# A change to a kernel

A Trainium2 kernel in raw Bass. Each change is traced through the code before it is run; then its result is given, and at the end why.

## The inputs

From the reference program:

~~~python
kernel_name = 'mk_seq_preln_d2_jaxref_r8_9f075a'
~~~

The reference program's inputs, by name, type and shape:

~~~text
L0_attn_x: float32 [1, 1024, 512]
L0_attn_Wqkv: float32 [512, 384]
L0_attn_bqkv: float32 [384]
L0_attn_Wo: float32 [128, 512]
L0_attn_bo: float32 [512]
L0_ffn_w1: float32 [1792, 512]
L0_ffn_mean_w1: float32 [1792, 512]
L0_ffn_w2: float32 [512, 1792]
L0_ffn_mean_w2: float32 [512, 1792]
L0_ffn_w3: float32 [1792, 512]
L0_ffn_mean_w3: float32 [1792, 512]
L1_attn_q_a_w: float32 [512, 192]
L1_attn_q_a_norm_w: float32 [192]
L1_attn_q_b_w: float32 [192, 6144]
L1_attn_kv_a_w: float32 [512, 128]
L1_attn_kv_a_norm_w: float32 [64]
L1_attn_kv_b_w: float32 [64, 8192]
L1_attn_o_w: float32 [4096, 512]
L1_attn_idx_wq_w: float32 [512, 2048]
L1_attn_idx_wk_w: float32 [512, 128]
L1_attn_idx_weights_w: float32 [512, 16]
L1_ffn_lora_A: float32 [8, 16, 512]
L1_ffn_lora_B: float32 [8, 512, 16]
L1_ffn_W: float32 [512, 512]
L1_ffn_bias: float32 [512]
L1_ffn_lora_weights: float32 [8]
~~~

## The kernel

This version passes the check below. Parts that the changes do not touch are left out, as marked.

~~~python
from contextlib import ExitStack
import numpy as np
import concourse.bass as bass
from concourse import mybir
F32 = mybir.dt.float32
F32R = mybir.dt.float32r
BF16 = mybir.dt.bfloat16
I8 = mybir.dt.int8
ALU = mybir.AluOpType
ACT = mybir.ActivationFunctionType
AXX = mybir.AxisListType.X
P = 128
S = 1024
HID = 512
NT = S // P
NK = HID // P
D0 = 128
INTER = 1792
NI = INTER // P
HEADS, NOPE, ROPE, VD = 32, 128, 64, 128
QKD = NOPE + ROPE
QR, KR = 192, 64
IDXH, IDXD, TOPK = 16, 128, 128
PAIRS = HEADS // 2
LATW = QR + KR + ROPE + IDXH
LORA_N, LORA_R, LORA_SCALE = 8, 16, 2.0
EPS = 1e-5
BIG = 1.0e30
FUTURE = -3.0e38
TAKEN = -3.3e38
LIFT, SHRINK = 3.2e38, 1.0e-8
WCHUNKS = 2 * NI + 16
RING = []
for _c in range(WCHUNKS):
    _slot = _c % 4
    _users = [_n for _n in range(_c) if RING[_n][0] == _slot]
    RING.append((_slot, _users[-1] if _users else None, len(_users)))
DOWN_CHUNKS = {0: 2, 1: 3, 2: 3, 3: 3, 4: 3, 5: 2}
W2_FROM = NI // 2
TRI = [P * (t * (t + 1) // 2) for t in range(NT + 1)]
# ... lines 41 to 46 stand in the diff
              "P8 F0 F1 P9 F2 F3 P10 P11 M0 P12 L0 M1 P13 L1 M2 P14 L2 P15 M3 L3".split()]
TAIL_ACT = {8: "F0 F1", 9: "F2 F3", 11: "E0 E1", 12: "R0 E2", 13: "R1 E3", 14: "R2"}
LAT_AT = 9
def ds(start, size):
    return bass.ds(start, size)
def items(order):
    return [(step[0], int(step[1:])) for step in order.split()]
ATT_PE = items("S0 S1 V0 V1 V2 V3 Z0 S2 V4 V5 V6 V7 T0 S3 T1 S4 T2 S5 T3 S6 O0 T4 S7 Y0 Y1 T5 Y2 T6 Y3 T7 O1 "
               "Y4 Y5 Y6 Y7")
ATT_ACT = items("C1 S0 S1 C2 V0 C1 S2 C2 V1 T0 C1 T1 S3 C1 T2 S4 C1 T3 S5 C2 S6 C2 O0 T4 C1 S7 C1 T5 C2 T6 C2 T7 O1")
ATT_DVE = items("S0 S1 V0 B0 S2 V1 T0 S3 T1 S4 T2 S5 T3 S6 O0 T4 S7 Y0 Y1 T5 Y2 T6 Y3 T7 O1 Y4 Y5 Y6 Y7")
FIRST_CHUNKS = {3: 4, 7: 2}
ADD_AT = {16: 0, 20: 4}
PE_ORDER = """T9 Q0+ S11 T10 V0 S12 T11 Q1+ T12 S13 T13 V1 T14 S14 T15 S15 T16 T17 V2 S0+ T18 T19 S1+ Q2+ T20 T21 S2+ S3+
    T22 T23 Q3+ S4+ T0+ V3 T1+ T2+ S5+ S6+ T3+ S7+ Y0 Y1 T4+ T5+ Y2 S8+ S9+ T6+ T7+ Y3 S10+ T8+"""
DVE_ORDER = """C4 S10 T8 Q0+ T9 T10 S11 T11 V0 S12 T12 C5 S13 Q1+ C6 T13 V1 T14 S14 T15 S15 T16 T17 C7 S0+ T18 T19 S1+ V2
    T20 T21 S2+ C0+ S3+ T22 T23 Q2+ C1+ T0+ Q3+ S4+ V3 T1+ S5+ S6+ C2+ S7+ T2+ T3+ C3+ Y0 T4+ Y1 T5+ Y2 S8+ T6+
    T7+ S9+ Y3"""
ACT_ORDER = """T10 T11 V0 T12 R0+ S11 S12 S13 T13 V1 T14 T15 S14 T16 T17 S15 T18 V2 T19 R1+ T20 T21 S0+ S1+ T22 W0 T23 S2+
    S3+ T0+ V3 T1+ R2+ W1 S4+ S5+ T2+ S6+ T3+ S7+ T4+ R3+ T5+ T6+ S8+ T7+ S9+ T8+ S10+ T9+"""
POOL_ORDER = """S8 S9 G0+ S10 S11 S12 R0+ G1+ S13 S14 S15 R1+ S0+ S1+ W0 S2+ G2+ S3+ W1 G3+ S4+ S5+ R2+ S6+ R3+ S7+"""
LAST_PE = """T9 S11 T10 V0 S12 T11 T12 S13 T13 V1 T14 S14 T15 S15 T16 T17 V2 T18 T19 A0 T20 A1 T21 A3 T22 T23 A2
    B0 B1 B2 B3 V3"""
# ... lines 70 to 74 left out
    for step in order.split():
# ... lines 76 to 94 left out
def build(nc, x_in, wqkv, bqkv, wo, bo, w1, m1, w2, m2, w3, m3, qa, qan, qb, kva, kvan, kvb, ow,
          iwq, iwk, iww, lA, lB, lW, lbias, lcoef, cos_q, sin_q, cos_k, sin_k, out,
          wq_d, wuvo_d, wfin_d):
    ctx = ExitStack()
    with ctx:
        def sem(name):
            return ctx.enter_context(nc.semaphore(name))
        def sbin(scope, name, shape, dt=F32):
            return scope.enter_context(nc.sbuf_tensor(name, shape, dt))
        def sb(name, shape, dt=F32):
            return sbin(ctx, name, shape, dt)
        x = sb("x", [P, NT * HID])
# ... lines 107 to 118 left out
        row_bc = sb("row_bc", [P, HID])
        n_scope = ExitStack()
        xn_t = sbin(n_scope, "xn_t", [P, 2, HID])
        n_scope.close()
        oT = sb("oT", [P, 2, HID], F32R)
# ... lines 124 to 126 left out
        w_scope = ExitStack()
        base = [sbin(w_scope, f"base{m}", [P, NI * 512]) for m in range(2)]
        q_scope = ExitStack()
        attn_raw = sbin(q_scope, "attn_raw", [P, NK * 3 * D0 + HID])
        bo_bc = sbin(q_scope, "bo_bc", [P, HID])
# ... lines 132 to 136 left out
        q_scope.close()
# ... lines 138 to 141 left out
        a_scope = ExitStack()
# ... lines 143 to 147 left out
        wo_h = sbin(a_scope, "wo_h", [P, HID], F32R)
        wo_l = sbin(a_scope, "wo_l", [P, HID], F32R)
# ... lines 150 to 152 left out
        a_scope.close()
        f_scope = ExitStack()
# ... lines 155 to 161 left out
        f_scope.close()
        xn1 = p0[:, 0:2, :].rearrange("p a s -> p (a s)").rearrange("p (t n) -> p t n", t=4)
        weff2 = (weff[:, 2, :], p0[:, 2, 0:512])
        w_scope.close()
        l_scope = ExitStack()
# ... lines 167 to 172 left out
        i_scope = ExitStack()
        iw = sbin(i_scope, "iw", [P, NT, IDXH])
# ... lines 175 to 184 left out
        t_scope = ExitStack()
        wlat_h = sbin(t_scope, "wlat_h", [P, NK, LATW], F32R)
        wlat_l = sbin(t_scope, "wlat_l", [P, NK, LATW], F32R)
        wlat_raw = sbin(t_scope, "wlat_raw", [P, NK, LATW])
        lat = sbin(t_scope, "lat", [P, NT, LATW])
        latn = sbin(t_scope, "latn", [P, NT, 384])
        lat_sq = sbin(t_scope, "lat_sq", [P, NT, QR])
        norm_bc = sbin(t_scope, "norm_bc", [P, QR + KR])
        cosk = sbin(t_scope, "cosk", [P, NT, ROPE // 2])
        sink = sbin(t_scope, "sink", [P, NT, ROPE // 2])
        rope_t = sbin(t_scope, "rope_t", [P, 2, NT, ROPE // 2])
        t_scope.close()
        r_scope = ExitStack()
        qb_raw = sbin(r_scope, "qb_raw", [P, 2, 2, 2 * QKD])
        kvb_raw = sbin(r_scope, "kvb_raw", [KR, 2, 512])
        ow_raw = (sbin(r_scope, "ow_raw", [P, 2, HID])[:], xn_t[:])
        qbT = sbin(r_scope, "qbT", [P, 2, QR])
        kvbT = sbin(r_scope, "kvbT", [P, 4, KR])
        pr_out = sbin(r_scope, "pr_out", [P, 2, 512 + HID])
        pr_hl = sbin(r_scope, "pr_hl", [P, 2, 512 + HID], F32R)
        lA_sb = sbin(r_scope, "lA_sb", [P, HID])
        lB_sb = sbin(r_scope, "lB_sb", [P, NK, P])
        lBT = sbin(r_scope, "lBT", [P, HID])
# ... lines 208 to 215 stand in the diff
        i_scope.close()
        h_scope = ExitStack()
        wq_h = sbin(h_scope, "wq_h", [P, 2, 2, 256], F32R)
        wq_l = sbin(h_scope, "wq_l", [P, 2, 2, 256], F32R)
        rop = sbin(h_scope, "rop", [P, 2, 2, 512])
        qc_h0 = sbin(h_scope, "qc_h0", [P, 2, S], F32R)
        qc_l0 = sbin(h_scope, "qc_l0", [P, 2, S], F32R)
        wuvo_h = sbin(h_scope, "wuvo_h", [P, 2, HID], F32R)
        wuvo_l = sbin(h_scope, "wuvo_l", [P, 2, HID], F32R)
        qc_h = [qc_h0, sbin(h_scope, "qc_h1", [P, 2, S], F32R)]
        qc_l = [qc_l0, sbin(h_scope, "qc_l1", [P, 2, S], F32R)]
        pm = sbin(h_scope, "pm", [P, 4, S])
        smx = sbin(h_scope, "smx", [P, 48])
        pTa_h = sbin(h_scope, "pTa_h", [P, 4, 512], F32R)
        pTa_l = sbin(h_scope, "pTa_l", [P, 4, 512], F32R)
        ol_f = sbin(h_scope, "ol_f", [P, 2, 512])
        ol_h = sbin(h_scope, "ol_h", [P, 2, S], F32R)
        ol_l = sbin(h_scope, "ol_l", [P, 2, S], F32R)
        wfin_h, wfin_l = (t[:].rearrange("p a s -> p (a s)").rearrange("p (k n) -> p k n", k=NK)
                          for t in (qc_h[0], qc_l[0]))
        h_scope.close()
        l_scope.close()
        def sems(prefix, names):
            return [sem(prefix + n) for n in names.split()]
        ld_a, ld_l, ld_e = sems("ld_", "a l e")
        ld_x = sems("ld_x", "0 1")
        ix_slot = sems("ix_", "ld0 ld1 ld2")
        ld_w = sems("ld_w", "0 1 2 3")
        consts, phase, st_out = sem("consts"), sem("phase"), sem("st_out")
        ln_xn, ln_tr, ln_hi, ln_lo = sems("ln_", "xn tr hi lo")
        rs_v, rs_s = sems("rs_", "v s")
        at_rv, at_rs, at_w, at_proj, at_q, at_qkv, at_vhi, at_v, at_b = sems("at_", "rv rs w proj q qkv vhi v b")
        at_wo, at_bv, at_z, at_zb = sems("at_", "wo bv z zb")
        at_s, at_max, at_exp, at_tr, at_hi, at_lo = sems("at_", "s max exp tr hi lo")
        at_o, at_ohi, at_ot, at_y, at_x = sems("at_", "o ohi ot y x")
        wt_d, wt_abs, wt_tot = sems("wt_", "d abs tot")
        ff_we, ff_tr, ff_hi, ff_lo = sems("ff_", "we tr hi lo")
        ff_we2, ff_tr2, ff_w2 = sems("ff_", "we2 tr2 w2")
        ff_gate, ff_up, ff_silu, ff_mul = sems("ff_", "gate up silu mul")
        fd_whi, fd_w, fd_hhi, fd_h, fd_mm, ff_y, ff_x = sems("fd_", "whi w hhi h mm y x")
        lt_ld, lt_w, lt_mm, lt_ev, lt_norm, lt_tr, lt_hi, lt_lo = sems("lt_", "ld w mm ev norm tr hi lo")
# ... lines 257 to 262 stand in the diff
        pr_st = sems("pr_st", "0 1")
        pr_pe = sem("pr_pe")
        hd_ldq, hd_ldu = sems("hd_ldq", "0 1"), sems("hd_ldu", "0 1")
        hd_go, hd_wz, hd_q, hd_ev, hd_mc, hd_rc, hd_rot, hd_qhi, hd_qlo = sems("hd_", "go wz q ev mc rc rot qhi qlo")
        hd_s, hd_max, hd_exp, hd_rec, hd_p, hd_tr, hd_hi, hd_lo = sems("hd_", "s max exp rec p tr hi lo")
        hd_o, hd_ocp, hd_of, hd_ohi, hd_olo, hd_y, hd_x = sems("hd_", "o ocp of ohi olo y x")
        en_ld, en_tb, en_bt, en_mm, en_f, en_hi, en_lo, en_st = sems("en_", "ld tb bt mm f hi lo st")
        en_rs, hd_last, en_bias, en_y, en_o, en_c = sems("en_", "rs last bias y o c")
        block = ctx.enter_context(nc.Block())
        def reach(e, signal, count):
            if count > 0:
                e.wait_ge(signal, count)
        def meet(e, n):
            e.drain().then_inc(phase, 1)
            e.wait_ge(phase, 5 * n)
        def f(ap):
            return ap.bitcast(F32)
        def mm3(pe, dst, lh, ll, rh, rl, start, stop):
            pe.matmul(dst, lh, rl, start=start, stop=False)
            pe.matmul(dst, ll, rh, start=False, stop=False)
            return pe.matmul(dst, lh, rh, start=False, stop=stop)
        def tile(t):
            return slice(t * P, (t + 1) * P)
        def xt(t):
            return x[:, t * HID:(t + 1) * HID]
# ... lines 288 to 290 left out
        def index_tiles(step):
            phase, head = divmod(step, IDXH)
            tiles = INDEX_TILES[phase]
            first = IDXH * sum(map(len, INDEX_TILES[:phase])) + head * len(tiles)
# ... lines 295 to 297 left out
        def score(n, t):
            return two_banks(score_bank(n), (t + 1) * P)
        def slot_free(n):
            return n - 3 if n < 48 else max(48, n - 1)
        def acc_of(t):
            return acc[:, TRI[t] - P:TRI[t + 1] - P]
# ... lines 304 to 327 left out
        def _(sp):
# ... lines 329 to 335 left out
            sp.dma_start(bo_bc[:], row(bo, HID)).then_inc(ld_a, 16)
            pairs = ((w1, m1), (w3, m3), (w2, m2))
            for chunk in range(WCHUNKS):
# ... lines 339 to 344 left out
                else:
                    c = slice((s % 4) * 448, (s % 4) * 448 + 448)
# ... lines 347 to 357 left out
            for a, w, src in ((0, QR, qa), (QR, KR + ROPE, kva), (QR + KR + ROPE, IDXH, iww)):
# ... lines 359 to 361 left out
            def load_index(step):
# ... lines 363 to 366 left out
                sp.dma_start(iwq_raw[:, step % 3],
                             iwq.rearrange("(k p) n -> p k n", p=P)[:, :, ds(step % IDXH * IDXD, IDXD)])\
# ... lines 369 to 387 left out
            def load_final(part):
                if part < NK:
                    sp.dma_start(lB_sb[:, part, :].rearrange("p (n r) -> p n r", n=LORA_N),
                                 lB[:, tile(part), :].rearrange("n p r -> p n r")).then_inc(en_ld, 16)
                elif part < NK + LORA_N:
                    n = part - NK
                    sp.dma_start(lc_col[n * LORA_R:(n + 1) * LORA_R, :], row(lcoef[n:n + 1], 1, LORA_R)).then_inc(en_ld, 16)
                elif part == NK + LORA_N:
                    sp.dma_start(lA_sb[:], lA.rearrange("n r d -> (n r) d")).then_inc(en_ld, 16)
                elif part == NK + LORA_N + 1:
                    sp.dma_start(lW_sb[:], lW.rearrange("(k p) n -> p k n", p=P)).then_inc(en_ld, 16)
            def store_pair(j):
                sp.wait_ge(pr_sp, j + 1)
                part = f(pr_buf[j % 2])
                sp.dma_start(wq_d[:, 0:P, ds(j * 256, 256)].rearrange("m p n -> p m n"), part[:, :, 0:256])\
                    .then_inc(pr_st[j % 2], 16)
                sp.dma_start(wq_d[:, P:QR, ds(j * 256, 256)].rearrange("m p n -> p m n"),
                             part[0:QR - P, :, 256:512]).then_inc(pr_st[j % 2], 16)
                sp.dma_start(wuvo_d[:, ds(j * P, P), :].rearrange("m p n -> p m n"), part[:, :, 512:1024])\
                    .then_inc(pr_st[j % 2], 16)
            def load_wq(pair):
                cols, slot = ds(pair * 256, 256), pair % 2
                for m, dst in enumerate((wq_h, wq_l)):
                    sp.dma_start(f(dst[:, slot, 0, :]), wq_d[m, 0:P, cols]).then_inc(hd_ldq[slot], 16)
                    sp.dma_start(f(dst[0:KR, slot, 1, :]), wq_d[m, P:QR, cols]).then_inc(hd_ldq[slot], 16)
                sp.dma_start(f(wq_h[KR:P, slot, 1, :]), wq_d[0, P:QR, cols]).then_inc(hd_ldq[slot], 16)
            def load_wuvo(pair):
                for m, dst in enumerate((wuvo_h, wuvo_l)):
                    sp.dma_start(f(dst[:, pair % 2, :]), wuvo_d[m, ds(pair * P, P), :]).then_inc(hd_ldu[pair % 2], 16)
            for step in range(2, STEPS + 8):
                if step < STEPS:
                    load_index(step)
                if step == 19:
                    sp.wait_ge(lt_lo, NT)
                    load_pair(0)
                    load_pair(1)
                if step - 4 in PAIR_AT:
                    load_pair(PAIR_AT[step - 4] + 2)
                if step - 8 in PAIR_AT:
                    store_pair(PAIR_AT[step - 8])
                if step >= 24:
                    load_final(step - 24)
# ... lines 430 to 435 stand in the diff
                if j + 2 < PAIRS:
                    load_pair(j + 2)
                if j > LATER:
                    store_pair(j - 1)
                if j == LATER + 2:
                    sp.wait_ge(en_lo, NK)
                    for m, src in enumerate((wfin_h, wfin_l)):
                        sp.dma_start(wfin_d[m], f(src).rearrange("p k n -> p (k n)")).then_inc(en_st, 16)
            store_pair(PAIRS - 1)
            sp.wait_ge(tk_mask, 5)
            load_wuvo(0)
            for m in range(2):
                sp.wait_ge(pr_st[m], 48 * PAIRS // 2)
            sp.wait_ge(en_st, 32)
            sp.drain().then_inc(hd_go, 1)
            for pair in range(1, PAIRS):
                if pair + 1 < PAIRS:
                    sp.wait_ge(hd_q, 4 * pair)
                    load_wq(pair + 1)
                if pair >= 2:
                    sp.wait_ge(hd_y, 4 * pair)
                load_wuvo(pair)
            sp.wait_ge(hd_s, 16 * (PAIRS - 1))
            for m, dst in enumerate((wfin_h, wfin_l)):
                sp.dma_start(f(dst).rearrange("p k n -> p (k n)"), wfin_d[m]).then_inc(ld_e, 16)
            sp.dma_start(row_bc[:], row(lbias, HID)).then_inc(ld_e, 16)
# ... lines 462 to 466 left out
        def _(pool):
# ... lines 468 to 482 left out
            def output_weights():
                pool.tensor_copy(wo_h[:], attn_raw[:, NK * 3 * D0:])
                pool.tensor_scalar(bv_f[:], ones[:], bq_col[:, 2:3], 0.0, ALU.mult, ALU.add)
# ... lines 486 to 490 left out
            def bias_rows(first):
                pool.wait_ge(at_zb, 1)
                for t in range(first, first + 4):
                    pool.tensor_tensor(xt(t), xt(t), bo_bc[:], ALU.add)
# ... lines 495 to 501 left out
                    output_weights()
                if chunk in ADD_AT:
                    bias_rows(ADD_AT[chunk])
                pool.wait_ge(ld_w[RING[chunk][0]], 32 * (RING[chunk][2] + 1))
                pool.tensor_tensor(slot, slot, base[m][:, s * width:(s + 1) * width], ALU.subtract).then_inc(wt_d, 1)
            pool.wait_ge(lt_ld, 48)
            pool.tensor_copy(wlat_h[:], wlat_raw[:])
            pool.drain()
            pool.tensor_tensor(wlat_l[:], wlat_raw[:], f(wlat_h[:]), ALU.subtract).then_inc(lt_w, 1)
            pool.wait_ge(ik_ld, 16)
            pool.tensor_copy(iwq_h[:, 1], iwq_raw[:, 2])
            pool.drain()
            pool.tensor_tensor(iwq_l[:, 1], iwq_raw[:, 2], f(iwq_h[:, 1]), ALU.subtract).then_inc(ik_w, 1)
            pool.memset(mbias[:, 0:P], 0.0)
            pool.drain()
            pool.affine_select(out=mbias[:, 0:P], in_=mbias[:, 0:P], compare_op=ALU.is_ge, fill=BIG, base=0,
                               pattern=[[-1, P]], channel_multiplier=1).then_inc(ix_mask, 1)
            def index_weights_lo(step):
                pool.wait_ge(ix_wh, step + 1)
                pool.tensor_tensor(iwq_l[:, step % 2], iwq_raw[:, step % 3], f(iwq_h[:, step % 2]),
                                   ALU.subtract).then_inc(ix_w, 1)
            def drop_later(phase):
                pool.wait_ge(ix_acc, (48, 80, 112)[phase])
                for t in INDEX_TILES[phase]:
# ... lines 526 to 531 stand in the diff
                pool.tensor_tensor(iqT_l[:, step % 2, 0:hi - lo], iq_f[:, step % 2, 0:hi - lo],
                                   f(iqT_h[:, step % 2, 0:hi - lo]), ALU.subtract).then_inc(ix_qlo, 1)
            def lat_rotate(o):
                kp = lat[:, :, QR + KR:QR + KR + ROPE].rearrange("p t (i two) -> p t i two", two=2)
                kt = latn[:, :, 256:384].rearrange("p t (a b c) -> p t a b c", a=2, b=2)
                pool.tensor_tensor(rope_t[:, 0], kp[:, :, :, o], cosk[:], ALU.mult)
                pool.tensor_tensor(rope_t[:, 1], kp[:, :, :, 1 - o], sink[:], ALU.mult)
                pool.drain()
                pool.tensor_tensor(kt[:, :, o, 0, :], rope_t[:, 0], rope_t[:, 1], ALU.add if o else ALU.subtract)\
                    .then_inc(lt_rot, 1)
                pool.drain()
            def lat_values():
                lv = latn[:, :, 256:384].rearrange("p t (a b c) -> p t a b c", a=2, b=2)[:, :, :, 1, :]
                vt = v3[:].rearrange("p t (m a c) -> p t m a c", m=3, a=2)
                pool.wait_ge(lt_norm, 1)
                pool.tensor_copy(vt[:, :, 0], lv)
                pool.tensor_copy(vt[:, :, 2], lv)
                pool.drain()
                pool.tensor_tensor(vt[:, :, 1], lv, f(vt[:, :, 0]), ALU.subtract).then_inc(lt_v, 1)
            def topk_mask(phase):
                for k, t in enumerate(INDEX_TILES[phase]):
                    pool.wait_ge(tk_rep, (45, 78)[phase] + k + 1)
                    pool.tensor_scalar(mbias[:, TRI[t]:TRI[t + 1]], acc_of(t), TAKEN, BIG, ALU.is_gt, ALU.mult)\
                        .then_inc(tk_mask, 1)
# ... lines 556 to 558 left out
                    .then_inc(pr_sp, 1)
            for step in range(3):
                index_weights_lo(step)
            index_lo(0)
            for step in range(STEPS):
                if step + 1 < STEPS:
                    index_lo(step + 1)
                if step + 3 < STEPS:
                    index_weights_lo(step + 3)
                if step in (IDXH, 2 * IDXH):
                    drop_later(step // IDXH - 1)
                if step == 1:
                    pool.wait_ge(lt_ev, NT)
                    pool.wait_ge(ld_l, 16 * 6)
                    lat_rotate(0)
                elif step == 3:
                    lat_rotate(1)
                elif step == 10:
                    lat_values()
                elif step == 18:
                    pool.wait_ge(lt_lo, NT)
                    pool.memset(pr_out[:], 0.0).then_inc(pr_z, 1)
                elif step == 33:
# ... lines 582 to 587 stand in the diff
            pool.wait_ge(hd_wz, 1)
            topk_mask(1)
            def rotate_add(p, i):
                pool.wait_ge(hd_rc, 4 * p + i + 1)
                pool.tensor_tensor(rop[:, i % 2, 0, :], rop[:, i % 2, 0, :], rop[:, i % 2, 1, :], ALU.add)\
                    .then_inc(hd_rot, 1)
            def rotate_lo(p, i):
                h, n = divmod(i, 2)
                c = slice(512 * n, 512 * n + 512)
                pool.wait_ge(hd_qhi, 4 * p + i + 1)
                pool.tensor_tensor(qc_l[p % 2][:, h, c], rop[:, i % 2, 0, :], f(qc_h[p % 2][:, h, c]),
                                   ALU.subtract).then_inc(hd_qlo, 1)
            for kind, i in TAIL_ORDER:
                if kind == "P":
                    split_pair(i)
                elif kind == "F":
                    pool.wait_ge(en_hi, i + 1)
                    pool.tensor_tensor(wfin_l[:, i, :], wf[i % 2], f(wfin_h[:, i, :]), ALU.subtract).then_inc(en_lo, 1)
                elif kind == "M":
                    c = slice(512 * (i % 2), 512 * (i % 2) + 512)
                    pool.wait_ge(hd_ev, i + 1)
                    pool.tensor_tensor(rop[:, i % 2, 0, :], rop[:, i % 2, 0, :], cosq[:, c], ALU.mult).then_inc(hd_mc, 1)
                    pool.tensor_tensor(rop[:, i % 2, 1, :], rop[:, i % 2, 1, :], sinq[:, c], ALU.mult).then_inc(hd_rc, 1)
# ... lines 611 to 616 left out
            def sum_lo(p, i):
                c = slice(512 * i, 512 * i + 512)
# ... lines 619 to 621 left out
            def head_period(period):
                for kind, i, p in steps(LAST_POOL if period == PAIRS - 1 else POOL_ORDER, period):
                    if kind == "S":
                        w = (i % NT + 1) * P
                        pool.wait_ge(hd_rec, 8 * p + i // 2 + 1)
                        pool.tensor_scalar(pm[:, i % 4, 0:w], pm[:, i % 4, 0:w], smx[:, 32 + i:33 + i], 0.0,
                                           ALU.mult, ALU.add).then_inc(hd_p, 1)
# ... lines 629 to 636 left out
            def last_scale(t):
                pool.wait_ge(en_rs, 1)
                pool.wait_ge(ln_tr, NT * 3 + t - 1)
                pool.tensor_scalar(norm_buf(3, t), xt(t), mv[:, t, 0:1], rs_out[:, t:t + 1],
                                   ALU.subtract, ALU.mult).then_inc(ln_xn, 1)
            def last_bias(t):
                pool.wait_ge(ln_xn, NT * 3 + t + 1)
                pool.tensor_tensor(xt(t), xt(t), row_bc[:], ALU.add).then_inc(en_bias, 1)
# ... lines 645 to 653 left out
        def _(act):
            COPY = ACT.Copy
            def sqrt(k, n, first=0):
                c = slice(first, first + n)
# ... lines 658 to 673 left out
            for half in range(2):
                act.wait_ge(at_rv, half + 1)
                c = slice(4 * half, 4 * half + 4)
# ... lines 677 to 762 left out
                reach(act, ix_q, step - 1)
                act.activation(iwq_h[:, step % 2], iwq_raw[:, step % 3], COPY).then_inc(ix_wh, 1)
            for step in NORM_EVICT.split():
                t = int(step[1:] or 0)
                if step[0] == "T":
                    act.wait_ge(ln_tr, NT * 2 + t + 1)
                    act.activation(xn_h[:, :, tile(t)], ps[:, t % 2, :].rearrange("p (k s) -> p k s", k=NK),
                                   COPY).then_inc(ln_hi, 1)
                elif step[0] == "L":
                    act.wait_ge(lt_mm, t + 1)
                    act.activation(lat[:, t, :], ps[:, 2 + t % 4, 0:LATW], COPY).then_inc(lt_ev, 1)
                elif step == "R":
                    sqrt(4, 4, 4)
            index_weights_hi(0)
            for b in range(2):
                act.wait_ge(ik_mm, b + 1)
                act.activation(ikT_h[:, b * 512:(b + 1) * 512], ps[:, b, :], COPY).then_inc(ik_hi, 1)
            def lat_hi(t):
                act.wait_ge(lt_tr, t + 1)
                act.activation(latT_h[:, :, tile(t)], ps[:, 6 + t % 2, 0:3 * P].rearrange("p (k s) -> p k s", k=3),
                               COPY).then_inc(lt_hi, 1)
            def index_hi(step):
                lo, hi = INDEX_COLS[step // IDXH]
                act.wait_ge(ix_q, step + 1)
# ... lines 787 to 795 stand in the diff
                reach(act, pr_mm, j)
                act.activation(kvbT[:].rearrange("p a n -> p (a n)"), ps[:, bank, 0:4 * KR], COPY).then_inc(pr_tev, 1)
                act.wait_ge(pr_t, 2 * j + 2)
                act.activation(qbT[:].rearrange("p a n -> p (a n)"), ps[:, bank + 1, 0:2 * QR], COPY).then_inc(pr_tev, 1)
                reach(act, pr_sp, j - 1)
                for k, parts in ((0, P), (1, QR - P)):
                    rot = qb_raw[0:parts, j % 2, k, :].rearrange("p (h r) -> p h r", h=2)[:, :, NOPE:QKD]\
                        .rearrange("p h (c two) -> p h two c", two=2)
                    last = act.activation(wq_view(j, k, parts)[:, :, :, 0, :], rot, COPY)
                last.then_inc(pr_pe, 1)
            def pair_evict(j):
                act.wait_ge(pr_mm, j + 1)
                for k, parts in ((0, P), (1, QR - P)):
                    src = ps[0:parts, pair_bank(j), 256 + P * k:256 + P * k + P]
                    act.activation(wq_view(j, k, parts)[:, :, :, 1, :],
                                   src.rearrange("p (h two c) -> p h two c", h=2, two=2), COPY,
                                   scale=-float(QKD) ** -0.5)
                act.activation(pr_out[:, j % 2, 512:1024], ps[:, pair_bank(j) + 1, :], COPY).then_inc(pr_out_w, 1)
            def pair_hi(j):
                act.wait_ge(pr_out_w, j + 1)
                reach(act, pr_st[j % 2], 48 * (j // 2))
                act.activation(pr_buf[j % 2][:, 0, :], pr_out[:, j % 2, :], COPY).then_inc(pr_ev, 1)
            index_weights_hi(1)
# ... lines 819 to 824 left out
                    index_weights_hi(step + 3)
                if LAT_AT <= step < LAT_AT + NT:
                    lat_hi(step - LAT_AT)
                if step - 1 in PAIR_AT:
                    pair_evict(PAIR_AT[step - 1])
                if step in PAIR_AT:
                    if PAIR_AT[step] == 0:
                        act.wait_ge(pr_z, 1)
                    pair_transposed(PAIR_AT[step])
                index_relu(step)
                if step == 3:
                    sqrt(5, 16)
                if step - 1 in PAIR_AT:
                    pair_hi(PAIR_AT[step - 1])
            def rotate_hi(p, i):
                h, n = divmod(i, 2)
                act.wait_ge(hd_rot, 4 * p + i + 1)
                act.activation(qc_h[p % 2][:, h, 512 * n:512 * n + 512], rop[:, i % 2, 0, :],
                               COPY).then_inc(hd_qhi, 1)
            def rotate_evict(i):
                reach(act, hd_qlo, i - 1)
                act.wait_ge(hd_q, i + 1)
                act.activation(rop[:, i % 2, 0, :], ps[:, i, :], COPY)
# ... lines 848 to 853 stand in the diff
                act.activation(wfin_h[:, k, :], ps[:, FINAL_BANKS[k], :], COPY).then_inc(en_hi, 1)
            act.wait_ge(en_ld, 16 * (2 + NK + LORA_N))
            act.activation(lc2_col[:], lc_col[:], COPY, scale=LORA_SCALE).then_inc(en_c, 1)
            pair_transposed(LATER)
            act.wait_ge(en_tb, 1)
            act.wait_ge(en_c, 1)
            act.activation(lBT[:], ps[:, 0, :], ACT.Identity, scale=lc2_col[:]).then_inc(en_bt, 1)
            for j in range(LATER, PAIRS):
                if j + 1 < PAIRS:
                    pair_transposed(j + 1)
                pair_evict(j)
                pair_hi(j)
                for step in TAIL_ACT.get(j, "").split():
                    i = int(step[1:])
                    if step[0] == "F":
                        final_evict(i)
                    elif step[0] == "E":
                        rotate_evict(i)
                    else:
                        if i == 0:
                            act.wait_ge(en_st, 32)
                        rotate_hi(0, i)
            for k, t in enumerate(INDEX_TILES[2]):
                act.wait_ge(tk_rep, 110 + k + 1)
                act.activation(mbias[:, TRI[t]:TRI[t + 1]], acc_of(t), ACT.Relu, bias=shift[:], scale=SHRINK)\
                    .then_inc(tk_last, 1)
            rotate_hi(0, 3)
            def sum_half(p, i):
                h, b = divmod(i, 2)
                mine, other = slice(KR * h, KR * h + KR), slice(KR * (1 - h), KR * (1 - h) + KR)
# ... lines 884 to 925 left out
        def _(dve):
# ... lines 927 to 932 left out
            def root(n, first):
                c = slice(first, first + n)
# ... lines 935 to 937 left out
                dve.tensor_tensor(q, r, r, ALU.mult)
                dve.drain()
                dve.tensor_tensor(q, q, v, ALU.mult)
                dve.drain()
                dve.tensor_scalar(q, q, -0.5, 1.5, ALU.mult, ALU.add)
                dve.drain()
                dve.tensor_tensor(r, r, q, ALU.mult)
# ... lines 945 to 949 left out
            def norm_stats(l, k):
# ... lines 951 to 953 left out
                dve.tensor_scalar(rs_var[:, 0:NT], mv[:, :, 1], EPS, None, ALU.add)
# ... lines 955 to 959 left out
            def norm_scale(l, t):
                if t >= (4 if l == 1 else 2):
                    dve.wait_ge(ln_tr, NT * l + t - (3 if l == 1 else 1))
                dve.tensor_scalar(norm_buf(l, t), xt(t), mv[:, t, 0:1], rs_out[:, t:t + 1],
                                  ALU.subtract, ALU.mult).then_inc(ln_xn, 1)
            def half_norm(k, first, n=4):
# ... lines 966 to 969 left out
                dve.tensor_scalar(rs_var[:, first:first + n], mv[:, first:first + n, 1], EPS, None, ALU.add)
                rsqrt(k, n, first)
            def first_norm(half):
                c = slice(4 * half, 4 * half + 4)
# ... lines 974 to 980 left out
                dve.tensor_scalar(rs_var[:, c], mv[:, c, 1], EPS, None, ALU.add)
# ... lines 982 to 994 left out
            for u in range(4):
                m, n = divmod(u, 2)
                c = slice(512 * n, 512 * n + 512)
                dve.wait_ge(at_q, u + 1)
                dve.scalar_tensor_tensor(qkT_l[:, m, c], ps[:, u, :], bq_col[:, m:m + 1], f(qkT_h[:, m, c]),
                                         ALU.add, ALU.subtract).then_inc(at_qkv, 1)
# ... lines 1001 to 1004 left out
            def means(m, a, b):
                dve.tensor_reduce(coef[:, m:m + 1], ps[:, 7, a:b], AXX, ALU.add)
                dve.drain()
                dve.tensor_scalar(coef[:, m:m + 1], coef[:, m:m + 1], 1.0 / (INTER * HID), None, ALU.mult)
                dve.drain()
            def effective(s, k):
                dve.scalar_tensor_tensor(weff[:, k, :], sgn[k][:, ds(s * 512, 512)], coef[:, k:k + 1],
                                         base[k][:, ds(s * 512, 512)], ALU.mult, ALU.add).then_inc(ff_we, 1)
            def effective_down(s):
                reach(dve, ff_tr2, s - 1)
                sg, bs, dst = (a.rearrange("p (c n) -> p c n", c=NK) for a in (sgn[2][:], base[2][:], weff2[s % 2]))
                dve.scalar_tensor_tensor(dst, sg[:, :, ds(s * P, P)], coef[:, 2:3], bs[:, :, ds(s * P, P)],
                                         ALU.mult, ALU.add).then_inc(ff_we2, 1)
# ... lines 1018 to 1024 left out
            for kind, i in ATT_DVE:
# ... lines 1026 to 1028 left out
                if kind == "B":
                    dve.wait_ge(at_z, 1)
                    dve.tensor_tensor(bo_bc[:], bo_bc[:], ps[:, 5, :], ALU.add).then_inc(at_zb, 1)
# ... lines 1032 to 1043 left out
                if kind == "S":
# ... lines 1045 to 1047 left out
                    dve.tensor_scalar(sm0[:, NT + i:NT + i + 1], sm0[:, i:i + 1], -float(D0) ** -0.5, None, ALU.mult)\
                        .then_inc(at_max, 1)
                elif kind == "T":
                    for c in range(2):
                        dve.wait_ge(at_hi, 2 * i + c + 1)
                        dst = (slice(None), slice(4 * c, 4 * c + 4), tile(i % 4))
# ... lines 1054 to 1063 left out
                else:
                    dve.wait_ge(at_b, i // 4 + 1)
                    dve.wait_ge(at_y, i + 1)
                    dve.scalar_tensor_tensor(xt(i), ps[:, 7 - i % 2, :], sm0[:, 3 * NT + i:3 * NT + i + 1], xt(i),
                                             ALU.mult, ALU.add).then_inc(at_x, 1)
# ... lines 1069 to 1080 left out
            def gate_mul(g, half):
                dve.wait_ge(ff_silu, 2 * g + half + 1)
                dve.wait_ge(ff_up, 2 * g + half + 1)
                dve.tensor_tensor(h_chunk(g, half), ps[:, 2 + half, :], xn_t[:, half, :], ALU.mult).then_inc(ff_mul, 1)
            def down_lo(g):
# ... lines 1086 to 1089 left out
                for half in range(2):
                    c = slice(512 * half, 512 * half + 512)
# ... lines 1092 to 1111 left out
            def down_add(i):
                dve.wait_ge(ff_y, i + 1)
                dve.tensor_tensor(xt(i), xt(i), ps[:, i, :], ALU.add).then_inc(ff_x, 1)
# ... lines 1115 to 1143 left out
            for b in range(2):
                c = slice(512 * b, 512 * b + 512)
# ... lines 1146 to 1148 left out
            dve.tensor_scalar(iw[:], lat[:, :, QR + KR + ROPE:LATW], float(IDXH) ** -0.5 * float(IDXD) ** -0.5, None,
                              ALU.mult)
# ... lines 1151 to 1153 left out
            def lat_squares(a, w):
                dve.tensor_tensor(lat_sq[:, :, 0:w], lat[:, :, a:a + w], lat[:, :, a:a + w], ALU.mult)
                dve.drain()
            def lat_means(c, w):
                dve.tensor_reduce(rs_var[:, NT * c:NT * c + NT], lat_sq[:, :, 0:w], AXX, ALU.add)
                dve.drain()
                dve.tensor_scalar(rs_var[:, NT * c:NT * c + NT], rs_var[:, NT * c:NT * c + NT], 1.0 / w, EPS,
                                  ALU.mult, ALU.add)
            def lat_scale(t):
                dve.scalar_tensor_tensor(latn[:, t, 0:QR], lat[:, t, 0:QR], rs_out[:, t:t + 1], norm_bc[:, 0:QR],
                                         ALU.mult, ALU.mult)
                dve.scalar_tensor_tensor(lv[:, t], lat[:, t, QR:QR + KR].rearrange("p (a c) -> p a c", a=2),
                                         rs_out[:, NT + t:NT + t + 1],
                                         norm_bc[:, QR:QR + KR].rearrange("p (a c) -> p a c", a=2),
                                         ALU.mult, ALU.mult)
# ... lines 1169 to 1173 left out
                elif step == 2:
                    lat_squares(QR, KR)
                    lat_means(1, KR)
                    dve.drain().then_inc(rs_v, 1)
                elif step == 4:
                    newton(5, 16)
                    dve.wait_ge(ld_l, 16 * 6)
                elif step in (5, 6):
                    for t in range(4 * (step - 5), 4 * (step - 5) + 4):
                        lat_scale(t)
                elif step == 7:
                    dve.drain()
                    dve.tensor_copy(latn[:, :, QR:256], latn[:, :, P:QR]).then_inc(lt_norm, 1)
                elif LAT_AT <= step < LAT_AT + NT:
                    t = step - LAT_AT
                    src = ps[:, 6 + t % 2, :]
                    dve.wait_ge(lt_hi, t + 1)
                    dve.tensor_tensor(latT_l[:, :, tile(t)],
                                      src[:, 0:3 * P].rearrange("p (k s) -> p k s", k=3)[:, 0:3:2, :],
                                      f(latT_h[:, 0:3:2, tile(t)]), ALU.subtract)
                    dve.tensor_tensor(latT_h[KR:P, 1, tile(t)], src[KR:P, P:2 * P],
                                      f(latT_h[KR:P, 1, tile(t)]), ALU.subtract).then_inc(lt_lo, 1)
            def index_sum(step):
# ... lines 1197 to 1214 stand in the diff
                    dve.max(top8[:, k, :], acc_of(t)).then_inc(tk_max, 1)
                for k, (n, t) in enumerate(tiles):
                    dve.wait_ge(tk_max, n + 1)
                    dve.match_replace(acc_of(t), top8[:, k, :], acc_of(t), TAKEN).then_inc(tk_rep, 1)
            def rotate(p, i):
                c, bank = slice(512 * (i % 2), 512 * (i % 2) + 512), Q_BANKS[i]
                lo, hi = slice(0, KR), slice(KR, P)
                dve.wait_ge(hd_q, 4 * p + i + 1)
                reach(dve, hd_qlo, 4 * p + i - 1)
                dve.tensor_tensor(rop[:, i % 2, 0, :], ps[:, bank, :], cosq[:, c], ALU.mult)
                dve.tensor_tensor(rop[lo, i % 2, 1, :], ps[hi, bank, :], sinq[hi, c], ALU.mult)
                dve.tensor_tensor(rop[hi, i % 2, 1, :], ps[lo, bank, :], sinq[lo, c], ALU.mult).then_inc(hd_rc, 1)
            for step in range(STEPS):
                index_sum(step)
                lat_work(step)
                if step >= IDXH:
                    topk_round(step - IDXH)
            for step in range(2 * IDXH, STEPS):
                topk_round(step)
            dve.wait_ge(tk_mask, 5)
            dve.wait_ge(hd_go, 1)
            def output_add(i, bank):
                return dve.tensor_tensor(xt(i), xt(i), ps[:, bank, :], ALU.add).then_inc(hd_x, 1)
            def sum_add(p, i):
                h, b = divmod(i, 2)
                r = slice(KR * h, KR * h + KR)
                dve.wait_ge(hd_ocp, 4 * p + i + 1)
                dve.tensor_tensor(ol_f[r, b, :], ps[r, 6, :], ol_f[r, b, :], ALU.add).then_inc(hd_of, 1)
            def head_period(period):
                for kind, i, p in steps(LAST_DVE if period == PAIRS - 1 else DVE_ORDER, period):
                    if kind == "S":
# ... lines 1246 to 1251 left out
                        dve.tensor_tensor_reduce(out=pm[:, i % 4, 0:w], in0=two_banks(2 * (i % 2), w),
                                                 in1=mbias[:, TRI[t]:TRI[t + 1]], scale=1.0, scalar=3.0 * BIG,
                                                 op0=ALU.add, op1=ALU.min, accum_out=smx[:, i:i + 1])\
# ... lines 1255 to 1260 left out
                    elif kind == "P":
# ... lines 1262 to 1264 left out
                        dve.tensor_scalar(pm[:, i % 4, :], pm[:, i % 4, :], smx[:, 32 + i:33 + i], None, ALU.mult)\
                            .then_inc(hd_last, 1)
                    elif kind == "T":
                        tq, c, nk = GROUP[i]
                        dh, dl = (pTa_h[:], pTa_l[:]) if tq % NT < 4 else (pTx_h, pTx_l)
                        at = (slice(None), slice(4 * c, 4 * c + nk), tile(tq % 4))
# ... lines 1271 to 1288 left out
            def last_out(t):
                dve.wait_ge(en_bias, t + 1)
                dve.wait_ge(en_y, t + 1)
                dve.tensor_tensor(xt(t), xt(t), ps[:, OUT_BANKS[t], :], ALU.add).then_inc(en_o, 1)
# ... lines 1293 to 1328 left out
        def _(pe):
# ... lines 1330 to 1341 left out
            for u in range(4):
                m, n = divmod(u, 2)
                c = slice(512 * n, 512 * n + 512)
# ... lines 1345 to 1368 left out
            for kind, i in ATT_PE:
# ... lines 1370 to 1381 left out
                if kind == "S":
# ... lines 1383 to 1386 left out
                    for n in range(2):
                        c = slice(512 * n, 512 * n + 512)
# ... lines 1389 to 1422 left out
            def project(g, k, half, done):
                tokens = slice(512 * half, 512 * half + 512)
# ... lines 1425 to 1488 left out
            for b in range(2):
                c = slice(512 * b, 512 * b + 512)
# ... lines 1491 to 1494 left out
            def index_project(step):
                par, c = step % 2, slice(*INDEX_COLS[step // IDXH])
# ... lines 1497 to 1514 left out
            def index_scores(step):
                par, first = step % 2, INDEX_COLS[step // IDXH][0]
                pe.wait_ge(ix_qlo, step + 1)
                for n, t in index_tiles(step):
                    w = (t + 1) * P
                    q = slice(t * P - first, t * P - first + P)
                    if n < 4:
                        reach(pe, lt_ev, NT)
                    reach(pe, ix_acc, slot_free(n))
                    for b in range(1 if t < 4 else 2):
                        c = slice(512 * b, min(w, 512 * b + 512))
# ... lines 1526 to 1528 left out
            def pair_transposes(j):
# ... lines 1530 to 1532 left out
                if j == LATER + 1:
                    pe.wait_ge(ix_acc, 7 * IDXH)
# ... lines 1535 to 1542 left out
            def pair_products(j):
                bank = pair_bank(j)
                pe.wait_ge(pr_tev, 2 * j + 2)
                for h in range(2):
                    c = slice(256 + h * KR, 256 + (h + 1) * KR)
                    pe.matmul(ps[:, bank, c], qbT[:, h, 0:P], kvbT[:, 2 * h, :], start=True, stop=True)
                    c = slice(384 + h * KR, 384 + (h + 1) * KR)
# ... lines 1550 to 1568 left out
            def queries(p, i):
# ... lines 1570 to 1581 left out
                w, c, bank = slice(h * P, h * P + P), slice(512 * n, 512 * n + 512), Q_BANKS[i] if p else i
# ... lines 1583 to 1618 left out
            def head_period(period):
                for kind, i, p in steps(LAST_PE if period == PAIRS - 1 else PE_ORDER, period):
                    if kind == "S":
# ... lines 1622 to 1632 left out
                        for b in range(1 if t < 4 else 2):
                            c = slice(512 * b, min(w, 512 * b + 512))
# ... lines 1635 to 1652 left out
                    elif kind == "V":
# ... lines 1654 to 1666 left out
                        for k in range(nk):
                            q = slice(max(0, k - 4 * b) * P, 512)
# ... lines 1669 to 1747 left out
def kernel(**inputs):
# ... lines 1749 to 1756 left out
    args.append(nc.dram_tensor("out", (1, S, HID), F32, kind="ExternalOutput").ap())
    for name, shape in (("wq", (2, QR, PAIRS * 256)), ("wuvo", (2, PAIRS * P, HID)),
                        ("wfin", (2, P, NK * HID))):
# ... lines 1760 to 1762 left out
~~~

## The check

Each version is built for the chip and then run in the instruction-level simulator with its race detector on. The run must end, and the outputs must be finite and agree with the reference within bounds. A version can fail by a data race, a semaphore race, a deadlock, NaN or inf, wrong values, a read of memory that it has not written, or a refusal by the build. The simulator fills memory that was never written with NaN and refuses most reads of bytes that still belong to an earlier tile.

## Change 1, to the kernel above

~~~diff
--- before.py
+++ after.py
@@ -41,6 +41,7 @@
 INDEX_TILES = ((1, 2, 3), (4, 5), (6, 7))
 INDEX_COLS = ((P, 512), (512, 768), (768, 1024))
 STEPS = 3 * IDXH
+SPLIT_TILE, SPLIT_COLS = NT - 1, 512
 PAIR_AT = {24: 0, 28: 1, 32: 2, 34: 3, 37: 4, 39: 5, 42: 6, 44: 7}
 LATER = len(PAIR_AT)
 TAIL_ORDER = [(_step[0], int(_step[1:])) for _step in
@@ -208,8 +209,11 @@
         lc_col = sbin(r_scope, "lc_col", [P, 1])
         lc2_col = sbin(r_scope, "lc2_col", [P, 1])
         lW_sb = sbin(r_scope, "lW_sb", [P, NK, HID])
+        pr_even = sbin(r_scope, "pr_even", [P, 2, 512 + HID], F32R)
+        g_scope = ExitStack()
+        gpart = sbin(g_scope, "gpart", [P, 2, SPLIT_COLS])
+        g_scope.close()
         wf0 = sbin(r_scope, "wf0", [P, HID])
-        pr_even = sbin(r_scope, "pr_even", [P, 2, 512 + HID], F32R)
         pr_buf = (pr_even[:], pr_hl[:])
         wf = (wf0[:], lB_sb[:].rearrange("p k n -> p (k n)"))
         r_scope.close()
@@ -257,6 +261,7 @@
         lt_rot, lt_v = sems("lt_", "rot v")
         ik_ld, ik_w, ik_mm, ik_hi, ik_lo = sems("ik_", "ld w mm hi lo")
         ix_wh, ix_w, ix_q, ix_qhi, ix_qlo, ix_s, ix_r, ix_acc, ix_mask = sems("ix_", "wh w q qhi qlo s r acc mask")
+        ix_gr, ix_gm, ix_ga = sems("ix_", "gr gm ga")
         tk_max, tk_rep, tk_mask, tk_last = sems("tk_", "max rep mask last")
         pr_t, pr_tev, pr_mm, pr_out_w, pr_ev, pr_z, pr_sp = sems("pr_", "t tev mm out ev z sp")
         pr_ldq, pr_ldo = sems("pr_ldq", "0 1"), sems("pr_ldo", "0 1")
@@ -430,6 +435,7 @@
             for m in range(2):
                 sp.wait_ge(pr_st[m], 48)
             sp.wait_ge(ix_acc, 7 * IDXH)
+            sp.wait_ge(ix_ga, IDXH)
             load_wq(0)
             load_wq(1)
             for j in range(LATER, PAIRS):
@@ -526,6 +532,17 @@
                     d = acc[:, TRI[t] - P + t * P:TRI[t] + t * P]
                     pool.affine_select(out=d, in_=d, compare_op=ALU.is_ge, fill=FUTURE, base=0,
                                        pattern=[[-1, P]], channel_multiplier=1).then_inc(ix_mask, 1)
+            def part_sum(head):
+                part, total = gpart[:, head % 2, :], acc_of(SPLIT_TILE)[:, 0:SPLIT_COLS]
+                w = iw[:, SPLIT_TILE, head:head + 1]
+                pool.wait_ge(ix_gr, head + 1)
+                if head == 0:
+                    pool.tensor_scalar(total, part, w, 0.0, ALU.mult, ALU.add).then_inc(ix_ga, 1)
+                else:
+                    pool.tensor_scalar(part, part, w, 0.0, ALU.mult, ALU.add).then_inc(ix_gm, 1)
+                    pool.wait_ge(ix_gm, head)
+                    pool.wait_ge(ix_ga, head)
+                    pool.tensor_tensor(total, total, part, ALU.add).then_inc(ix_ga, 1)
             def index_lo(step):
                 lo, hi = INDEX_COLS[step // IDXH]
                 pool.wait_ge(ix_qhi, step + 1)
@@ -582,6 +599,9 @@
                     topk_mask(0)
                 if step - 2 in PAIR_AT:
                     split_pair(PAIR_AT[step - 2])
+                if step > 2 * IDXH:
+                    part_sum(step - 1 - 2 * IDXH)
+            part_sum(IDXH - 1)
             drop_later(2)
             pool.wait_ge(ix_mask, NT)
             pool.memset(f(wq_l[KR:P, :, 1, :]), 0.0).then_inc(hd_wz, 1)
@@ -787,9 +807,16 @@
                 act.activation(iq_f[:, step % 2, 0:hi - lo], ps[:, step % 2, 0:hi - lo], COPY)
                 act.activation(iqT_h[:, step % 2, 0:hi - lo], ps[:, step % 2, 0:hi - lo], COPY).then_inc(ix_qhi, 1)
             def index_relu(step):
+                head = step % IDXH
                 for n, t in index_tiles(step):
                     act.wait_ge(ix_s, n + 1)
-                    act.activation(score(n, t), score(n, t), ACT.Relu).then_inc(ix_r, 1)
+                    if t == SPLIT_TILE:
+                        reach(act, ix_ga, head - 1)
+                        act.activation(gpart[:, head % 2, :], score(n, t)[:, 0:SPLIT_COLS], ACT.Relu).then_inc(ix_gr, 1)
+                        part = score(n, t)[:, SPLIT_COLS:]
+                        act.activation(part, part, ACT.Relu).then_inc(ix_r, 1)
+                    else:
+                        act.activation(score(n, t), score(n, t), ACT.Relu).then_inc(ix_r, 1)
             def pair_transposed(j):
                 bank = pair_bank(j)
                 act.wait_ge(pr_t, 2 * j + 1)
@@ -848,6 +875,7 @@
                 act.activation(rop[0:KR, i % 2, 1, :], ps[KR:P, i, :], COPY)
                 act.activation(rop[KR:P, i % 2, 1, :], ps[0:KR, i, :], COPY).then_inc(hd_ev, 1)
             def final_evict(k):
+                act.wait_ge(ix_ga, IDXH)
                 act.wait_ge(en_mm, k + 1)
                 reach(act, en_lo, k - 1)
                 act.activation(wf[k % 2], ps[:, FINAL_BANKS[k], :], COPY).then_inc(en_f, 1)
@@ -1197,18 +1225,21 @@
                 head, tiles = step % IDXH, index_tiles(step)
                 for n, t in tiles:
                     w = iw[:, t, head:head + 1]
+                    c = slice(SPLIT_COLS if t == SPLIT_TILE else 0, (t + 1) * P)
                     dve.wait_ge(ix_r, n + 1)
                     if head == 0:
-                        dve.tensor_scalar(acc_of(t), score(n, t), w, None, ALU.mult).then_inc(ix_acc, 1)
+                        dve.tensor_scalar(acc_of(t)[:, c], score(n, t)[:, c], w, None, ALU.mult).then_inc(ix_acc, 1)
                     else:
                         dve.wait_ge(ix_acc, n - len(tiles) + 1)
-                        dve.scalar_tensor_tensor(acc_of(t), score(n, t), w, acc_of(t), ALU.mult, ALU.add)\
-                            .then_inc(ix_acc, 1)
+                        dve.scalar_tensor_tensor(acc_of(t)[:, c], score(n, t)[:, c], w, acc_of(t)[:, c],
+                                                 ALU.mult, ALU.add).then_inc(ix_acc, 1)
             def topk_round(step):
                 tiles = index_tiles(step)
                 for k, (n, t) in enumerate(tiles):
                     if step % IDXH == 0:
                         dve.wait_ge(ix_mask, t + 1)
+                        if t == SPLIT_TILE:
+                            dve.wait_ge(ix_ga, IDXH)
                         reach(dve, tk_rep, (0, 48, 80)[step // IDXH])
                     else:
                         dve.wait_ge(tk_rep, n - len(tiles) + 1)
~~~

### Trace

1. The diff, hunk by hunk.
 - Constants: `SPLIT_TILE, SPLIT_COLS = NT - 1, 512`, i.e. tile 7 and 512 columns.
 - SBUF: `pr_even` moves ahead of `wf0`. `gpart` [P,2,512] opens and closes in `g_scope`, and `wf0` then lands on its first half.
 - Semaphores: `ix_gr`, `ix_gm`, `ix_ga`.
 - SP: a wait `ix_ga >= 16` before `load_wq(0)`.
 - Pool: `part_sum(head)` touches `gpart`, `iw` and acc tile 7 columns 0:512. It is called for steps 33..47 and once more after the loop.
 - ACT: `index_relu` splits tile 7 into an activation to `gpart` and one in place. `final_evict` waits on `ix_ga`.
 - DVE: `index_sum` takes columns 512:1024 for tile 7, and `topk_round` waits `ix_ga >= 16` for tile 7.

2. Layout inside `r_scope`, in bytes per partition.
 - `qb_raw` 6144, `kvb_raw` 4096, first `ow_raw` 4096, `qbT` 1536, `kvbT` 1024, `pr_out` 8192, `pr_hl` 8192, `lA_sb`, `lB_sb` and `lBT` 2048 each, two columns 8, `lW_sb` 8192: the sum is 47624.
 - `pr_even` is at about 47624..55816, `gpart` at about 55816..59912, `wf0` at about 55816..57864. The scope's end grows by 2048.
 - Does the growth overflow SBUF? The total cannot be formed, because lines 107-118 and 175-184 are left out. `h_scope` alone sums to 110784 from the same base, so a modest hidden part of `i_scope` leaves the peak where it was. The growth is 2 KiB, with no evidence of a refusal.

3. Does the moved `pr_even` hit a live `t_scope` tensor?
 - With LATW = 336: three wlat tensors 16128, `lat` to 26880, `latn` to 39168, `lat_sq` to 45312, `norm_bc` to 46336, `cosk` to 47360, `sink` to 48384, `rope_t` to 50432.
 - `pr_even` now covers most of `sink` and all of `rope_t`. Both are last used by Pool in `lat_rotate(1)` at step 3, followed by a `drain`.
 - The first `pr_even` write is ACT's `pair_hi(0)` at step 25. ACT has passed `act.wait_ge(pr_z, 1)` at step 24, and Pool raises `pr_z` at step 18. That orders the pair.
 - `gpart` begins above 50432 and touches no `t_scope` tensor.

4. `wf0` against `gpart`.
 - ACT is the only printed writer of `wf0`, in `final_evict`, now behind `act.wait_ge(ix_ga, IDXH)`. At 16, every Pool read and write of `gpart` is done, so the overlay closes.

5. The `h_scope` overlay: could a head tensor be written over `gpart`, `pr_even` or `wf0` too early?
 - SP's `load_wq` has its own `ix_ga` wait. The `wq_l` memset stands on Pool after `part_sum(15)` and `drop_later(2)`.
 - ACT's first writes there are `final_evict(0)` at j = 8, which waits, and then `rotate_evict` at j = 11. Pool's M items wait on `hd_ev`, raised after those.
 - `wuvo` loads and the DVE head work come after `store_pair(15)` and `hd_go` respectively. The early tensors fill the first 32768 bytes (`wq`, `rop`, `qc_h0`, `qc_l0`). `pr_even` sits at least 47624 above the start of `r_scope`, past them, as does `wf0`. No early writer reaches the moved tensors.

6. Counting `part_sum`.
 - Head 0: Pool waits `ix_gr >= 1`, writes acc columns 0:512, and `ix_ga` becomes 1.
 - Head 1: waits `ix_gr >= 2`, scales slot 1, `ix_gm` = 1, waits gm >= 1 and ga >= 1, adds, ga = 2.
 - Head 7: gm = 7, waits 7 and 7, ga = 8. Head 15: gm = 15, ga = 16.
 - The calls are `step - 33` for 33..47, heads 0..14, plus head 15 after the loop: 16 calls, each head once.
 - Each new semaphore has one incrementing engine. The Trainium skill (GPSIMD Engine Reference) says consecutive Pool instructions do not order different cores. Here both read-after-write pairs carry explicit waits as well.

7. Slot reuse on ACT.
 - Head h writes slot h % 2 after `reach(act, ix_ga, head - 1)`. Head 2 needs ga >= 1, so slot 0's head 0 read is finished. Head 15 needs ga >= 14, so head 13 is finished. Exact.

8. PSUM reuse.
 - ACT reads the first bank of tile 7 with only `ix_gr` attached, and PE's reuse waits on `ix_acc` through `slot_free(n)`. Is that read covered?
 - `ix_acc` follows DVE's `ix_r` wait, and `ix_r` sits on the later ACT instruction. The Trainium skill's tensor-engine page gives ACT a strict FIFO queue, and `index_hi` relies on the same form: `iq_f` has no increment of its own before `ix_qhi`.
 - To avoid resting on usage alone: the second activation is the next instruction on that strict FIFO engine and streams 512 columns after the first has streamed its own. The first bank's read is therefore finished when `ix_r` fires.
 - DVE now reads only the second bank, after `ix_r`. No bank meets two engines.

9. Operands.
 - Pool touches only SBUF (`gpart`, `iw`, acc), so the ban on PSUM from Pool is respected.
 - `w` is [P,1] fp32. `tensor_scalar` with a pointer scalar and 0.0 is ordinary.
 - Slices of `score(n, 7)` are 0:512 and 512:1024 of width 1024. For tile 6 the slice is 0:896, the whole tile. `two_banks` is in left-out lines; it is matched against 2-D `acc_of(t)`.

10. `iw` on Pool: is DVE's write ordered before Pool reads it?
 - Pool passed `ix_acc >= 48` in `drop_later(0)`. Those increments belong to DVE instructions that read `iw`, issued after the write. The lines directly following the write are left out, but DVE's own reads come after them.

11. Deadlock.
 - ACT at step s (head h) needs `part_sum(h - 2)`, which Pool runs at the end of its step s-1. Before it Pool needs `index_lo(s)` (ACT's `index_hi(s)`, which must precede scores and relu of s) and weights s+2 (ACT step s-1).
 - It also needs `split_pair` of the pair keyed s-3, whose `pair_hi` ran at ACT step s-2. All of these precede ACT's relu at s.
 - At step 33, `topk_mask(0)` needs `tk_rep` 48, from DVE step 31, which has no `ix_ga` wait.
 - `pair_hi(4)` at ACT 38 needs `store_pair(2)` at SP step 40. That needs iwq slot release from about Pool step 34, which depends on relu 33 at most. No cycle.
 - After the loop, `part_sum(15)` needs relu 47 only.

12. The reader of the full row.
 - `dve.max(acc_of(7))` first runs with step % 16 = 0, behind `ix_mask >= 8` and `ix_ga >= 16`. `drop_later(2)` selects columns 896:1024 of tile 7, disjoint from Pool's columns. Phase 1 rounds touch tiles 4 and 5.
 - Values: relu, times w, plus sum in head order, fp32, as in the old formula.

13. Weighing. No fault was found. The riskiest new access is ACT's write into `gpart` beside Pool's in-place scale, closed by `reach(act, ix_ga, head - 1)`. Next is DVE's full-row read, closed by `dve.wait_ge(ix_ga, IDXH)`. What remains is the unseen space total and `two_banks`. The forecast is a pass.

Verdict before the run: it passes the check (chance of passing: 88 in 100).

### Result

The version passed the check. It also gave the right result on a Trainium2 chip.

## Why change 1 passed

A near version failed with a data race:

~~~text
RaceCondition: Single-core race (core 0)
WRITE(wq_h) without proper synchronization with prior op READ(iw) which is Pool instruction #230, but this WRITE is only synchronized with Pool instructions through #229. The current op is SDMA packets on HWDGE queue of SP (qSPDynamicHW) engines 0,1,2,3,4,5,6,7,8,9,10,11,12,13,14,15 (#236 on engine 0).
[cut]
~~~

From that version to this one:

~~~diff
--- before.py
+++ after.py
@@ -436,4 +436,5 @@
                 sp.wait_ge(pr_st[m], 48)
             sp.wait_ge(ix_acc, 7 * IDXH)
+            sp.wait_ge(ix_ga, IDXH)
             load_wq(0)
             load_wq(1)
~~~

The weak place is `iw`. It is the first tensor of `i_scope` and takes 8 × 16 × 4 = 512 bytes. `i_scope.close()` is followed by `h_scope`, whose first tensor `wq_h` takes 4096 bytes from the same base, so `load_wq(0)` overwrites `iw`.

Before the change DVE's `index_sum` was the printed reader of the head weights, and `sp.wait_ge(ix_acc, 7 * IDXH)`, 112, covered it. `part_sum` adds a Pool reader, through `w = iw[:, SPLIT_TILE, head:head + 1]`, that `ix_acc` does not count.

The near version lacks only `sp.wait_ge(ix_ga, IDXH)`. Its message names WRITE(`wq_h`) by the SP queue against READ(`iw`) by Pool #230, ordered only through #229. That read is likely the scaling of `part_sum(IDXH - 2)`, head 14: `ix_acc` at 112 implies ACT's relu of head 15, whose `reach(act, ix_ga, head - 1)` orders Pool only through the add of head 13. The scaling of head 15 comes later and is unordered too; the message does not name the head.

With the wait, `ix_ga` reaches 16 only at the last add. That add stands behind `pool.wait_ge(ix_gm, head)`, 15, which the last scaling meets on completion, so every `iw` read is over. The deciding rule, that a write over reused bytes must be ordered after every earlier reader, comes from the message; the overlay comes from the code.

The trace in hindsight. The forecast was right, but the trace closed the main risk only in part. Step 5 met the deciding line, "SP's `load_wq` has its own `ix_ga` wait", yet asked only about `gpart`, `pr_even` and `wf0`. Step 10 treated `iw` only as a read after DVE's write, and step 13 ranked two other accesses first. Nowhere is `iw` placed under `wq_h`. The result settles the space total left open in step 2, and for this run the left-out `two_banks` shape of step 9 and the left-out lines of steps 10 and 11.

To carry over. When work moves to another engine, list every tensor it newly reads, small weights included. For each one, check that whoever later overwrites those bytes is also ordered after the new reader, as here by a wait on a semaphore of the new reader.
